# A change to a kernel

A Trainium2 kernel in raw Bass for eight cores. Each change is traced through the code before it is run; then its result is given, and at the end why.

## The inputs

From the reference program:

~~~python
kernel_name = 'mk_recurrent_d1_jaxref_1024_0486b5'
def setup_inputs(seed: int = 0):
    np.random.seed(seed)
    _w = jnp.asarray
    def _L0_attn_setup():
        import jax, jax.numpy as jnp
        import numpy as np
        NUM_HEADS = 16
        USE_MASKING = True
        NEG_INF = -1000000000.0
        key = jax.random.key(seed)
        k1, k2 = jax.random.split(key)
        B, S, D = (2, 2048, 1024)
        x = jax.random.normal(k1, (B, S, D), dtype=jnp.float32)
        qkv_weights = jax.random.normal(k2, (D, 3 * D), dtype=jnp.float32) * (1.0 / np.sqrt(D))
        return {'x': x, 'qkv_weights': qkv_weights}
    _L0_attn_in = _L0_attn_setup()
    def _L0_ffn_setup():
        import jax, jax.numpy as jnp
        import numpy as np
        B, S, IN, OUT = (4, 8192, 1024, 1024)
        EPS = 1e-06
        def _xla_quantized_matmul(x2d, weight_q, weight_scale):
            amax = jnp.max(jnp.abs(x2d), axis=-1, keepdims=True)
            x_scale = jnp.maximum(amax, EPS) / 127.0
            x_q = jnp.clip(jnp.round(x2d / x_scale), -128, 127).astype(jnp.int8)
            acc = jax.lax.dot_general(x_q, weight_q, (((1,), (1,)), ((), ())), preferred_element_type=jnp.int32)
            return acc.astype(jnp.float32) * x_scale * weight_scale[None, :]
        key = jax.random.key(seed)
        k1, k2, k3, k4 = jax.random.split(key, 4)
        x = jax.random.normal(k1, (B, S, IN), dtype=jnp.float32)
        weight_q = jax.random.randint(k2, (OUT, IN), -128, 128, dtype=jnp.int32).astype(jnp.int8)
        weight_scale = jax.random.uniform(k3, (OUT,), dtype=jnp.float32, minval=0.001, maxval=0.01)
        bias = jax.random.normal(k4, (OUT,), dtype=jnp.float32) * 0.01
        return {'x': x, 'weight_q': weight_q, 'weight_scale': weight_scale, 'bias': bias}
    _L0_ffn_in = _L0_ffn_setup()
    _d = {
        "L0_attn_x": _L0_attn_in["x"],
        "L0_attn_qkv_weights": _L0_attn_in["qkv_weights"],
        "L0_ffn_weight_q": _L0_ffn_in["weight_q"],
        "L0_ffn_weight_scale": _L0_ffn_in["weight_scale"],
        "L0_ffn_bias": _L0_ffn_in["bias"],
    }
    _x0 = _d["L0_attn_x"]
    _d["L0_attn_x"] = jax.random.normal(jax.random.fold_in(jax.random.key(seed), 1), (4, 4096, 1024), dtype=_x0.dtype)
    del _x0
    return _d
~~~

## The kernel

This version passes the check below. Parts that the changes do not touch are left out, as marked.

~~~python
import numpy as np
import ml_dtypes
import concourse.bass as bass
import concourse.mybir as mybir
from contextlib import ExitStack
from concourse.bass_utils import run_bass_kernel_spmd
F32 = mybir.dt.float32
BF16 = mybir.dt.bfloat16
I8 = mybir.dt.int8
AF = mybir.ActivationFunctionType
ALU = mybir.AluOpType
AX = mybir.AxisListType
D = 1024
DL = 512
NPAIR = 4
NH = 8
TC = 512
EPS_LN = 1e-5
EPS_Q = 1e-6
INV127 = 1.0 / 127.0
MAGIC = 12582912.0
NE = 6
NQ = 5
NX = 6
ORDER = (3, 0, 4, 1, 5, 2, 6, 7)
FFN = (0, 0, 4, 2, 5, 4, 7, 10)
LAG, HOLD = 3, 1
class Plan:
    def __init__(self, NT, NC):
        self.NT, self.NC = NT, NC
        self.seq = []
        self.units = [(c, h, w) for c in ORDER for h in range(NH) for w in range(2 * c + 2)]
        self.group = {(c, h): n for n, (c, h) in enumerate((c, h) for c in ORDER for h in range(NH))}
        self.ends = {}
        for u, (c, h, w) in enumerate(self.units):
            self.ends[c, h] = u
        self.first_part()
        self.second_part()
        self.residuals()
        self.place = {}
        count = {}
        for e in self.seq:
            key = self.ended(e) if e[0] in ("v", "q", "f") else e
            if key is None:
                continue
            for name in (e[0],) + (("gate",) if e[0] in ("gt", "gm", "out") else ()):
                self.place[name, key] = count.get(name, 0)
                count[name] = count.get(name, 0) + 1
        self.banks()
    @staticmethod
    def split(e):
        n = 3 if e[0] == "q" else 2
        return e[:n], e[n:] or None
    def ended(self, e):
        key, part = self.split(e)
        return key if part in (None, (1, 7)) else None
    def banks(self):
        self.bank, self.before = {}, {}
        last, turn = [None] * 4, 0
        for e in self.seq:
            if e[0] not in ("tr", "v", "q", "xt", "f"):
                continue
            key, part = self.split(e)
            if e[0] == "tr":
                at = (e[1] % 2,)
            elif e[0] in ("v", "q") and part is None:
                turn = 1 - turn
                at = (turn + 2 if key in self.soon else turn,)
            elif part in (None, (0, 0)):
                at = (0, 1)
            else:
                continue
            self.bank[key] = at[0]
            self.before[key] = sorted({last[b] for b in at if last[b]}, key=str)
            for b in at:
                last[b] = key
    def at(self, *key):
        return self.place[key[0], key]
    def pieces(self, u):
        c, h, w = self.units[u]
        if w < 2 * c:
            return ((2 * w, 0, 0), (2 * w + 1, 0, 512))
        if w == 2 * c:
            return ((4 * c, 0, 0), (4 * c + 3, 384, 128))
        return ((4 * c + 1, 128, 0), (4 * c + 2, 256, 256))
    def gate(self, *key):
        return self.place["gate", key]
    def token(self, n):
        return 4 * ORDER[n // 4 - 1] + n % 4
    def residuals(self):
        seq, self.added = [], []
        for e in self.seq:
            seq.append(e)
            if e == self.begun:
                seq.extend((("res", 0), ("res", 1)))
            if e[0] in ("gt", "out"):
                self.added.append(e)
                seq.append(("res", len(self.added) + 1))
        self.seq = [e for e in seq if e[0] != "res" or e[1] < len(self.added)]
    def first_part(self):
# ... lines 101 to 105 left out
        NV = 4 * ORDER[0] + 4
        over = min(NV, 20)
        soon = [(NT - over + over * j // NV, ("v", j)) for j in range(NV)]
        soon += [(max(NT - NPAIR + f, NV - 1), ("q", ORDER[0], f)) for f in range(NPAIR)]
        self.soon = {e for i, e in soon}
# ... lines 111 to 129 left out
    def fillers(self):
        NT, NC, NU = self.NT, self.NC, len(self.units)
        at = {x: n for n, x in enumerate(self.units)}
        groups = []
        def add(e, by, after=-1):
            if e not in self.soon:
                groups.append({"e": e, "w": 0.45 if e[0] == "xt" else 2.0, "by": by, "after": after})
        for m, c in enumerate(ORDER):
            for f in range(NPAIR):
                before = NPAIR * m + f - NQ
                after = self.ends[ORDER[before // NPAIR], 2 * (before % NPAIR) + 1] if before >= 0 else -1
                add(("q", c, f), min(at[c, 2 * f, 0] - 5, at[c, 0, 2 * c + 1] if f else NU), after)
            if c > max(ORDER[:m], default=-1):
                for j in range(4 * max(ORDER[:m], default=-1) + 4, 4 * c + 4):
                    add(("v", j), at[c, 0, j // 2 if j < 4 * c else 2 * c + (j % 4 in (1, 2))] - 12)
        dues = []
        for c, many in zip(ORDER, FFN):
            length = NH * (2 * c + 2) - (16 if c == ORDER[-1] else 0)
            dues += [at[c, 0, 0] + length * (j + 1) // many - 4 for j in range(many)]
        for n, by in enumerate(dues):
            add(("xt", n), by - 6)
            add(("f", n), by, self.ends[self.token(n) // 4, NH - 1] + LAG if n >= 4 else -1)
        groups.sort(key=lambda g: g["by"])
        return groups
    def second_part(self):
        NT, NC, units, seq = self.NT, self.NC, self.units, self.seq
        NU = len(units)
        room = [1.0 if w < 2 * c else 0.2 for c, h, w in units]
        groups = self.fillers()
        have = set(self.soon)
        open_group = []
        later = []
        gated = set()
        outs = []
        now = {"u": -1, "end": -9, "steps": 0}
        def fire(item):
# ... lines 166 to 176 left out
            if kind == "pq":
                after(99, 2, "xtq", n)
        def after(steps, upto, kind, n):
            later.append((now["steps"] + steps, now["u"] + upto, (kind, n)))
        def later_due():
            for item in list(later):
                if item in later and (item[0] <= now["steps"] or item[1] <= now["u"]):
                    fire(item)
        def all_later(kinds):
            while any(it[2][0] in kinds for it in later):
                fire(next(it for it in later if it[2][0] in kinds))
        def flush():
            while outs and len(gated) == 4:
                seq.append(("out", outs.pop(0)))
        def prepare(n):
            if n + 1 < NT:
                after(0, 1, "pl", n + 1)
            if n < NT:
                after(0, 1, "pn", n)
                after(3, 4, "pm", n)
                after(10, 7, "pq", n)
        def begin(g):
            groups.remove(g)
            e = g["e"]
            if e[0] != "xt":
                open_group.extend(e + (half, k) for half in (0, 1) for k in range(8))
            else:
                all_later(("pl", "pn", "pm", "pq"))
                seq.append(e)
                now["end"] = now["u"]
                prepare(e[1] + 1)
        def step():
            e = open_group.pop(0)
            key, part = self.split(e)
            if e[0] == "f" and part == (0, 7):
                all_later(("th", "gate"))
            seq.append(e)
            now["steps"] += 1
            if part == (1, 7):
                have.add(key)
                now["end"] = now["u"]
                if e[0] == "f":
                    after(2, 4, "th", e[1])
                    after(6, 7, "gate", e[1])
        def pace(u):
            most = 0.0
            w = 0.125 * len(open_group)
            r, v = 0.0, u
            for g in groups:
                while v < g["by"] and v < NU:
                    r += room[v]
                    v += 1
                w += g["w"]
                most = max(most, w / max(r, 0.5))
            return most
        def may(g, u):
            if g["e"][0] in ("xt", "f"):
                first = next(h for h in groups if h["e"][0] in ("xt", "f"))
                if first is not g or g["e"][0] == "xt" and any(
                        it[2][0] in ("pq", "xtq") for it in later):
                    return False
            if now["end"] > u - 2:
                return False
            return g["after"] < u
        def demand(e):
            while e not in have:
                if open_group:
                    step()
                else:
                    begin(next(g for g in groups if g["e"] == e))
        def av(u):
            c, h, w = units[u]
            if h == 0:
                for jb, o, base in self.pieces(u):
                    demand(("v", jb))
            seq.append(("av", u))
            if w == 2 * c + 1:
                for f in range(NPAIR):
                    demand(("q", c, f))
                seq.append(("no", self.group[c, h]))
                if c == ORDER[-1] and h % 2:
                    outs.append(h // 2)
                    flush()
# ... lines 260 to 262 left out
        pend = []
        credit = 0.0
        for u, (c, h, w) in enumerate(units):
            now["u"] = u
            demand(("q", c, h // 2))
            seq.append(("sc", u))
            pend.append(u)
            while len(pend) > LAG and not (units[pend[0]][2] == 0 and len(pend) <= LAG + HOLD):
                av(pend.pop(0))
            credit += room[u] * pace(u)
            held = any(units[v][2] == 2 * units[v][0] + 1 for v in pend[:1])
            if not held:
                later_due()
            while credit > 0.0:
                if open_group:
                    credit -= 0.125
                    step()
                    if not held:
                        later_due()
                    continue
# ... lines 283 to 299 left out
def build_program(S=4096):
    NT = S // 128
    NC = S // TC
    G = S // 64
    plan = Plan(NT, NC)
    units = plan.units
    chunk_head = {n: ch for ch, n in plan.group.items()}
    nc = bass.Bass("TRN2", target_bir_lowering=False)
    x_h = nc.dram_tensor("x", [S, D], F32, kind="ExternalInput").ap()
    xr_h = nc.dram_tensor("xr", [S, DL], F32, kind="ExternalInput").ap()
    wq_h = nc.dram_tensor("wq", [D, DL], F32, kind="ExternalInput").ap()
    wk_h = nc.dram_tensor("wk", [D, DL], F32, kind="ExternalInput").ap()
    wv_h = nc.dram_tensor("wv", [D, DL], F32, kind="ExternalInput").ap()
    w8_h = nc.dram_tensor("w8", [D, DL], I8, kind="ExternalInput").ap()
    wsc_h = nc.dram_tensor("wsc", [DL], F32, kind="ExternalInput").ap()
    bia_h = nc.dram_tensor("bia", [DL], F32, kind="ExternalInput").ap()
    idb_h = nc.dram_tensor("idb", [128, 128], BF16, kind="ExternalInput").ap()
    out_h = nc.dram_tensor("out", [S, DL], F32, kind="ExternalOutput").ap()
    stack = ExitStack()
    def sb(name, shape, dt, st=stack):
        return st.enter_context(nc.sbuf_tensor(name, shape, dt))
    def ps(name, shape, dt):
        return stack.enter_context(nc.psum_tensor(name, shape, dt))
    def sem(name):
        return stack.enter_context(nc.semaphore(name))
    kT = sb("kT", [128, 4 * G, 64], BF16)
    v_aug = sb("v_aug", [128, NT, 8, 65], BF16)
# ... lines 327 to 330 left out
    idb = sb("idb_s", [128, 128], BF16)
# ... lines 332 to 339 left out
    xsc = sb("xsc", [128, NT], F32)
    linv = [sb(f"linv{i}", [128, 4], F32) for i in range(2)]
    wscB = sb("wscB", [128, DL], F32)
# ... lines 343 to 351 left out
    eT = [sb(f"eT{i}", [128, 1024], BF16) for i in range(NE)]
    x2 = [sb(f"x2_{i}", [128, D], F32) for i in range(2)]
    xqb = sb("xqb", [128, D], BF16)
    xqT = [sb(f"xqT{i}", [128, 8, 128], BF16) for i in range(2)]
    gB = sb("gB", [128, 4, DL], BF16)
    oS = [sb(f"oS{i}", [128, 4, 65], F32) for i in range(2)]
    z1 = sb("z1", [128, DL], F32)
    th = sb("th", [128, DL], F32)
    xres = [sb(f"xres{i}", [128, 512], F32) for i in range(2)]
    att = [xnT[:, c, :, :].rearrange("p k n -> p (k n)").bitcast(F32).rearrange(
        "p (t n) -> p t n", t=4) for c in range(NC)]
    sT = [ps(f"sT{i}", [128, 1024], F32) for i in range(2)]
    O = ps("O", [128, 2, 512], F32)
    pm = ps("pm", [128, 2, 512], F32)
    pmb = pm[:].bitcast(BF16)
    s_wk = [sem(f"wk_in{j}") for j in range(4)]
    s_wv, s_wq, s_w8 = (sem(n) for n in ("wv_in", "wq_in", "w8_in"))
    s_wkc = [sem("act_wk"), sem("pool_wk")]
    s_cst, s_id, s_st = sem("const_in"), sem("ident_in"), sem("out_at")
    s_x = [sem(f"x_in{i}") for i in range(NX)]
# ... lines 372 to 378 left out
    s_tr, s_xT, s_k, s_sca = sem("pe_tr"), sem("act_xnT"), sem("pe_k"), sem("dve_scatter")
    s_v, s_q, s_xt, s_f = (sem("pe_" + n) for n in ("v", "q", "xt", "ffn"))
    s_vev, s_qev, s_xqT, s_fev = (sem("dve_" + n) for n in ("v", "q", "xqT", "z"))
    s_pn, s_pmx, s_pq1, s_pq = sem("pool_xn"), sem("dve_max"), sem("dve_quant1"), sem("dve_quant")
    s_z, s_th, s_gt1, s_gate = sem("pool_z"), sem("act_tanh"), sem("dve_gate1"), sem("dve_gate")
    s_sc, s_exp, s_msk, s_av = sem("pe_scores"), sem("act_exp"), sem("pool_mask"), sem("pe_av")
    s_O, s_li, s_att, s_res = sem("dve_O"), sem("dve_linv"), sem("dve_att"), sem("pool_out")
    s_half1 = sem("pe_half")
    def weights(dst, src):
        return dict(out=dst[:], in_=src.rearrange("(kk p) f -> p kk f", p=128))
    def rows(h, c, P):
        return h[TC * c:TC * c + TC, 128 * P:128 * P + 128].rearrange("(t p) d -> p t d", p=128)
    def qplace(c, f):
        n = NPAIR * ORDER.index(c) + f
        return n % NQ, n // NQ
    def out_of_bank(key):
        return {"tr": s_xT, "v": s_vev, "q": s_qev, "xt": s_xqT, "f": s_fev}[key[0]], plan.at(*key) + 1
# ... lines 396 to 399 left out
    def staged(j):
        return wkst[j // 2][:, 2 * (j % 2):2 * (j % 2) + 2, :]
    def psum(key):
        b = plan.bank[key]
        return O[:, b - 2, :] if b >= 2 else pm[:, b, :]
    def sync_program(s):
        for e in plan.seq:
            if e[0] == "wk":
                for j in range(4):
                    s.dma_start(out=staged(j), in_=wk_h[256 * j:256 * j + 256, :].rearrange(
                        "(kk p) f -> p kk f", p=128)).then_inc(s_wk[j], 16)
            elif e[0] == "load":
                i = e[1]
                if i >= NX:
                    s.wait_ge(s_xn[i % 2], (i - NX) // 2 + 1)
                s.dma_start(out=xst[i % NX][:], in_=x_h[128 * i:128 * i + 128, :]).then_inc(s_x[i % NX], 16)
            elif e[0] == "pl":
                n, i = e[1], plan.token(e[1])
                if n < 2:
                    s.wait_ge(s_k, NT)
                else:
                    s.wait_ge(s_pq, n - 1)
                s.dma_start(out=x2[n % 2][:], in_=x_h[128 * i:128 * i + 128, :]).then_inc(s_x2[n % 2], 16)
            elif e[0] == "res":
                m = e[1]
                src, n = plan.added[m]
                if m >= 2:
                    s.wait_ge(s_res, m - 1)
                if src == "gt":
                    i = plan.token(n)
                    s.dma_start(out=xres[m % 2][:], in_=xr_h[128 * i:128 * i + 128, :]).then_inc(s_xr[m % 2], 16)
                else:
                    s.dma_start(out=xres[m % 2][:].rearrange("p (t d) -> p t d", t=4),
                                in_=rows(xr_h, ORDER[-1], n)).then_inc(s_xr[m % 2], 16)
            elif e[0] == "q" and plan.ended(e):
                c, f = e[1:3]
                p, n = qplace(c, f)
                s.wait_ge(s_qev, plan.at("q", c, f) + 1)
                for r in (0, 64):
                    s.dma_start(out=qT[64 - r:128 - r, 1, p, :], in_=qT[r:r + 64, 0, p, :]).then_inc(s_qsw[p], 16)
            elif e[0] == "gt":
                i = plan.token(e[1])
                s.wait_ge(s_res, plan.added.index(e) + 1)
                s.dma_start(out=out_h[128 * i:128 * i + 128, :], in_=att[i // 4][:, i % 4, :]).then_inc(s_st, 16)
            elif e[0] == "out":
                c, P = ORDER[-1], e[1]
                s.wait_ge(s_res, plan.added.index(e) + 1)
                s.dma_start(out=rows(out_h, c, P), in_=att[c][:, :, 128 * P:128 * P + 128]).then_inc(s_st, 16)
        s.wait_ge(s_st, 16 * NT)
    def pool_program(g):
        g.memset(nhalf[:], -0.5).then_inc(s_half, 1)
        for e in plan.seq:
# ... lines 452 to 484 left out
                g.wait_ge(s_x2[n % 2], 16 * (n // 2 + 1))
                g.tensor_scalar(x2[n % 2][:], x2[n % 2][:], rstd[:, i:i + 1], nmr[:, i:i + 1],
                                ALU.mult, ALU.add).then_inc(s_pn, 1)
            elif e[0] == "f" and e[2:] == (1, 7):
                g.wait_ge(s_fev, e[1] + 1)
                g.tensor_tensor(z1[:], z1[:], biaB[:], ALU.add).then_inc(s_z, 1)
            elif e[0] == "sc" and e[1] in masked:
                u = e[1]
                (jb, o, base), (jb2, o2, base2) = plan.pieces(u)
                apart = base2 + o2 - base - o
                dg = eT[u % NE][:, base + o:base + o + 2 * apart].rearrange(
                    "p (b n) -> p b n", b=2)[:, :, 0:128]
                g.wait_ge(s_exp, u + 1)
                g.affine_select(dg, dg, [[0, 2], [1, 128]], ALU.is_ge, 0.0, base=0,
                                channel_multiplier=-1).then_inc(s_msk, 1)
            elif e[0] in ("gt", "out"):
# ... lines 501 to 507 left out
                g.wait_ge(s_xr[m % 2], 16 * (m // 2 + 1))
                g.wait_ge(s_gate, plan.gate(*e) + 1)
                g.tensor_tensor(a, a, r, ALU.add).then_inc(s_res, 1)
    def vector_program(v):
        v.memset(v_aug[:, :, :, 64:65], 2.0).then_inc(s_ones, 1)
        for e in plan.seq:
            if e[0] == "stats":
# ... lines 515 to 527 left out
            elif e[0] == "pm":
                n = e[1]
                col = slice(n, n + 1)
                v.wait_ge(s_pn, n + 1)
                v.reduce_max(amx[:, col], x2[n % 2][:], AX.X, apply_absolute_value=True).then_inc(s_pmx, 1)
                v.wait_ge(s_pmx, 4 * n + 1)
                v.tensor_scalar_max(amx[:, col], amx[:, col], EPS_Q).then_inc(s_pmx, 1)
                v.wait_ge(s_pmx, 4 * n + 2)
                v.tensor_scalar_mul(xsc[:, col], amx[:, col], INV127)
                v.reciprocal(qinv[:, col], amx[:, col]).then_inc(s_pmx, 1)
                v.wait_ge(s_pmx, 4 * n + 3)
                v.tensor_scalar_mul(qinv[:, col], qinv[:, col], 127.0).then_inc(s_pmx, 1)
            elif e[0] == "pq":
# ... lines 541 to 545 left out
                if n >= 1:
                    v.wait_ge(s_xt, n)
                v.tensor_scalar_sub(xqb[:], x2[n % 2][:], MAGIC).then_inc(s_pq, 1)
            elif e[0] == "xt":
                n = e[1]
                v.wait_ge(s_xt, n + 1)
                v.tensor_copy(xqT[n % 2][:].rearrange("p k (r t) -> p r k t", r=2),
                              pmb[:, :, 0:512].rearrange("p r (k t) -> p r k t", k=8)).then_inc(s_xqT, 1)
            elif e[0] == "v" and plan.ended(e):
                key, part = plan.split(e)
                i = e[1]
                v.wait_ge(s_v, plan.at(*key) + 1)
                if part is None:
                    v.tensor_copy(v_aug[:, i, :, 0:64], psum(key).rearrange(
                        "p (h e) -> p h e", h=8)).then_inc(s_vev, 1)
                else:
                    v.tensor_copy(v_aug[:, i, :, 0:64].rearrange("p (g h) e -> p g h e", g=2),
                                  pm[:, :, 0:256].rearrange("p g (h e) -> p g h e", h=4)).then_inc(s_vev, 1)
            elif e[0] == "q" and plan.ended(e):
                key, part = plan.split(e)
                to = qT[:, 0, qplace(*key[1:])[0], :]
                v.wait_ge(s_q, plan.at(*key) + 1)
                if part is None:
                    v.tensor_copy(to, psum(key)).then_inc(s_qev, 1)
                else:
                    v.tensor_copy(to.rearrange("p (g n) -> p g n", g=2), pm[:, :, 0:256]).then_inc(s_qev, 1)
            elif e[0] == "f" and plan.ended(e):
                n = e[1]
                v.wait_ge(s_f, n + 1)
                if n == 0:
                    v.wait_ge(s_cst, 32)
                else:
                    v.wait_ge(s_gate, plan.gate("gt" if n > 4 else "gm", n - 1) + 1)
                v.scalar_tensor_tensor(z1[:].rearrange("p (g n) -> p g n", g=2), pm[:, :, 0:256],
                                       xsc[:, n:n + 1], wscB[:].rearrange("p (g n) -> p g n", g=2),
                                       ALU.mult, ALU.mult).then_inc(s_fev, 1)
            elif e[0] == "gt":
                n, i = e[1], plan.token(e[1])
                c, j = i // 4, i % 4
                v.wait_ge(s_th, n + 1)
                v.scalar_tensor_tensor(th[:], th[:], 1.0, z1[:], ALU.add, ALU.mult).then_inc(s_gt1, 1)
                v.wait_ge(s_gt1, plan.at(*e) + 1)
                v.wait_ge(s_att, plan.group[c, NH - 1] + 1)
                v.tensor_tensor(att[c][:, j, :], att[c][:, j, :], th[:], ALU.mult).then_inc(s_gate, 1)
            elif e[0] == "gm":
                n = e[1]
# ... lines 592 to 594 left out
            elif e[0] == "no":
                n = e[1]
                c, h = chunk_head[n]
                v.wait_ge(s_av, plan.ends[c, h] + 1)
                v.reduce_sum(oS[n % 2][:].rearrange("p t e -> p (t e)"),
                             O[:, :, 0:260].rearrange("p r n -> p n r"), AX.X).then_inc(s_O, 1)
                v.wait_ge(s_O, n + 1)
                v.reciprocal(linv[n % 2][:], oS[n % 2][:, :, 64]).then_inc(s_li, 1)
                v.wait_ge(s_li, n + 1)
                if h == 0:
                    v.wait_ge(s_q, 1 + max(plan.at("q", c, f) for f in range(NPAIR)))
                    v.wait_ge(s_v, 1 + max(plan.at("v", 4 * c + j) for j in range(4)))
                v.tensor_tensor(att[c][:, :, 64 * h:64 * h + 64], oS[n % 2][:, :, 0:64],
                                linv[n % 2][:].unsqueeze(2).to_broadcast([128, 4, 64]),
                                ALU.mult).then_inc(s_att, 1)
            elif e[0] == "out":
                P = e[1]
                a = att[ORDER[-1]][:, :, 128 * P:128 * P + 128]
                v.wait_ge(s_att, plan.group[ORDER[-1], 2 * P + 1] + 1)
                v.wait_ge(s_gate, plan.gate("gm", 3) + 1)
                v.tensor_tensor(a, a, gB[:, :, 128 * P:128 * P + 128], ALU.mult).then_inc(s_gate, 1)
    def scalar_program(a):
        a.dma_start(out=idb[:], in_=idb_h).then_inc(s_id, 16)
        a.wait_ge(s_half, 1)
        a.activation(warm[:], nhalf[:], AF.Identity)
        for e in plan.seq:
            if e[0] == "cast" and e[1] % 2 == 0:
                j = e[1]
                a.wait_ge(s_wk[j], 16)
                a.activation(Wk[:, 2 * j:2 * j + 2, :], staged(j), AF.Copy).then_inc(s_wkc[0], 1)
            elif e[0] == "cst":
                a.dma_start(out=wscB[:], in_=wsc_h.partition_broadcast(128)).then_inc(s_cst, 16)
                a.dma_start(out=biaB[:], in_=bia_h.partition_broadcast(128)).then_inc(s_cst, 16)
            elif e[0] == "norm" and e[1] % 2 == 0:
# ... lines 629 to 632 left out
                a.activation(xnb[i % 3][:], xst[i % NX][:], AF.Identity, bias=nmr[:, i:i + 1],
                             scale=rstd[:, i:i + 1]).then_inc(s_xn[0], 1)
            elif e[0] == "tr":
                i = e[1]
                c, j = i // 4, i % 4
                a.wait_ge(s_tr, i + 1)
                a.activation(xnT[:, c, :, 128 * j:128 * j + 128],
                             pmb[:, i % 2, :].rearrange("p (k f) -> p k f", k=8),
                             AF.Copy).then_inc(s_xT, 1)
            elif e[0] == "th":
                i = e[1]
                a.wait_ge(s_z, i + 1)
                a.activation(th[:], z1[:], AF.Tanh, scale=0.5).then_inc(s_th, 1)
            elif e[0] == "sc":
                u = e[1]
                (jb, o, base), (jb2, o2, base2) = plan.pieces(u)
                used = slice(base + o, base2 + 512)
                a.wait_ge(s_sc, u + 1)
                a.activation(eT[u % NE][:, used], sT[u % 2][:, used], AF.Exp, scale=0.125).then_inc(s_exp, 1)
    def tensor_program(t):
        def wait_out(key):
            sem_out, count = out_of_bank(key)
            t.wait_ge(sem_out, count)
        def bank_free(key):
            for x in plan.before[key]:
                wait_out(x)
        def half_rows(part, group, left, right, done):
            half, k = part
            if half == 1 and k == 0:
                t.wait_ge(s_half1, 2 * group + 2)
            for r in (0, 1):
                g = r ^ half
                ins = t.matmul(pm[:, g, 0:256], left[64 * r:64 * r + 64],
                               right[64 * r:64 * r + 64, 256 * g:256 * g + 256],
                               start=(half == 0 and k == 0), stop=(half == 1 and k == 7),
                               skip_group_check=True)
                if half == 0 and k == 7:
                    ins.then_inc(s_half1, 1)
            if half == 1 and k == 7:
                ins.then_inc(done, 1)
        halves = 0
        exps = 0
        for e in plan.seq:
            if e[0] == "tr":
                i = e[1]
                pv = pmb[:, i % 2, :]
                if i == 0:
                    t.wait_ge(s_id, 16)
                bank_free(e)
                t.wait_ge(s_xn[i % 2], i // 2 + 1)
                for k in range(8):
                    ins = t.transpose(pv[:, 128 * k:128 * k + 128],
                                      xnb[i % 3][:, 128 * k:128 * k + 128], idb[:])
                ins.then_inc(s_tr, 1)
            elif e[0] == "kk":
                i = e[1]
                c, j = i // 4, i % 4
                if i >= 4:
                    t.wait_ge(s_sca, i - 3)
                t.wait_ge(s_xT, i + 1)
                for m in (0, 1):
                    for k in range(8):
                        if i == 0 and m == 0 and k % 2 == 0:
                            t.wait_ge(s_wkc[k // 2 % 2], k // 4 + 1)
                        for h in (0, 1):
                            ins = t.matmul(
                                kbank(i)[64 * h:64 * h + 64, 256 * m:256 * m + 256],
                                xnT[:, c, k, 128 * j + 64 * m:128 * j + 64 * m + 64],
                                Wk[:, k, 256 * h:256 * h + 256], start=(k == 0), stop=(k == 7))
                ins.then_inc(s_k, 1)
            elif e[0] == "xt":
                n = e[1]
                bank_free(e)
                t.wait_ge(s_pq, n + 1)
                for k in range(8):
                    for r in (0, 1):
                        ins = t.transpose(pmb[:, r, 64 * k:64 * k + 64],
                                          xqb[64 * r:64 * r + 64, 128 * k:128 * k + 128],
                                          idb[64 * r:64 * r + 64, 64 * r:64 * r + 64])
                ins.then_inc(s_xt, 1)
            elif e[0] in ("v", "q", "f"):
                key, part = plan.split(e)
                if part in (None, (0, 0)):
                    bank_free(key)
                    if key == ("v", 0):
                        t.wait_ge(s_wv, 16)
                    elif key == ("q", ORDER[0], 0):
                        t.wait_ge(s_wq, 16)
                    elif e[0] == "f":
                        if e[1] == 0:
                            t.wait_ge(s_w8, 16)
                        wait_out(("xt", e[1]))
                    halves += part is not None
                if e[0] == "v":
                    i = e[1]
                    operands = [(xnT[:, i // 4, k, 128 * (i % 4):128 * (i % 4) + 128], Wv[:, k, :])
                                for k in range(8)]
                elif e[0] == "q":
                    c, f = key[1:]
                    operands = [(Wq[:, k, 128 * f:128 * f + 128], xnT[:, c, k, :]) for k in range(8)]
                else:
                    operands = [(xqT[e[1] % 2][:, k, :], w8s[:, k, :]) for k in range(8)]
                done = {"v": s_v, "q": s_q, "f": s_f}[e[0]]
                if part is None:
                    for k, (left, right) in enumerate(operands):
                        ins = t.matmul(psum(key), left, right, start=(k == 0), stop=(k == 7))
                    ins.then_inc(done, 1)
                else:
                    half_rows(part, halves - 1, *operands[part[1]], done)
            elif e[0] == "sc":
                u = e[1]
                c, h, w = units[u]
                p, n = qplace(c, h // 2)
                if u == 0:
                    t.wait_ge(s_sca, NT)
                if u >= 2 and u - 1 > exps:
                    t.wait_ge(s_exp, u - 1)
                    exps = u - 1
                if w == 0 and h % 2 == 0:
                    t.wait_ge(s_qsw[p], 32 * n + 32)
                for jb, o, base in plan.pieces(u):
                    r = jb % 2
                    at = 32 * h + 2 * (jb // 2)
                    ins = t.matmul(sT[u % 2][:, base + o:base + 512],
                                   kT[64 * r:64 * r + 64, at:at + 2, :].rearrange("p a m -> p (a m)"),
                                   qT[64 * r:64 * r + 64, int(r != h % 2), p, o:512], start=True, stop=True)
                ins.then_inc(s_sc, 1)
            elif e[0] == "av":
                u = e[1]
# ... lines 762 to 764 left out
                elif u + 1 > exps:
                    t.wait_ge(s_exp, u + 1)
                    exps = u + 1
                if u == 0:
                    t.wait_ge(s_ones, 1)
                    for key in sorted(plan.soon):
                        wait_out(key)
                elif w == 0:
                    t.wait_ge(s_O, plan.group[c, h])
                if h == 0:
                    t.wait_ge(s_vev, 1 + max(plan.at("v", jb) for jb, o, base in plan.pieces(u)))
                for jb, o, base in plan.pieces(u):
                    for it in range(o // 128, 4):
                        for r in (0, 1):
                            ins = t.matmul(
                                O[:, r, 65 * it:65 * it + 65],
                                eT[u % NE][64 * r:64 * r + 64, base + 128 * it:base + 128 * it + 128],
                                v_aug[64 * r:64 * r + 64, jb, h, :],
                                start=(jb == 0 and it == 0), stop=(jb == 4 * c + min(it, 2)),
                                skip_group_check=True)
                ins.then_inc(s_av, 1)
    def kbank(i):
        return sT[i // 2 % 2][:, 512 * (i % 2):512 * (i % 2) + 512]
    with nc.Block() as block:
        @block.sync
        def _(s):
            sync_program(s)
        @block.gpsimd
        def _(g):
            pool_program(g)
        @block.vector
        def _(v):
            vector_program(v)
        @block.scalar
        def _(s):
            scalar_program(s)
        @block.tensor
        def _(t):
            tensor_program(t)
    stack.close()
    return nc
_NC_CACHE = {}
def _get_nc(S):
    if S not in _NC_CACHE:
        _NC_CACHE[S] = build_program(S)
    return _NC_CACHE[S]
def kernel(L0_attn_x, L0_attn_qkv_weights, L0_ffn_weight_q, L0_ffn_weight_scale,
           L0_ffn_bias):
    x = np.asarray(L0_attn_x)
    W = np.asarray(L0_attn_qkv_weights)
# ... lines 815 to 817 left out
    B, S, D_ = x.shape
# ... lines 819 to 823 left out
        b, half = c // 2, c % 2
# ... lines 825 to 840 left out
        b, half = c // 2, c % 2
# ... lines 842 to 844 left out
~~~

## The check

Each version is built for the chip and then run in the instruction-level simulator with its race detector on. The run must end, and the outputs must be finite and agree with the reference within bounds. A version can fail by a data race, a semaphore race, a deadlock, NaN or inf, wrong values, a read of memory that it has not written, or a refusal by the build. The simulator fills memory that was never written with NaN and refuses most reads of bytes that still belong to an earlier tile.

## Change 1, to the kernel above

~~~diff
--- before.py
+++ after.py
@@ -19,12 +19,13 @@
 EPS_Q = 1e-6
 INV127 = 1.0 / 127.0
 MAGIC = 12582912.0
-NE = 6
+NE = 7
+NS = 3
 NQ = 5
 NX = 6
 ORDER = (3, 0, 4, 1, 5, 2, 6, 7)
 FFN = (0, 0, 4, 2, 5, 4, 7, 10)
-LAG, HOLD = 3, 1
+LAG, HOLD = 3, 2
 class Plan:
     def __init__(self, NT, NC):
         self.NT, self.NC = NT, NC
@@ -50,10 +51,10 @@
     @staticmethod
     def split(e):
         n = 3 if e[0] == "q" else 2
-        return e[:n], e[n:] or None
+        return e[:n], e[n] if len(e) > n else None
     def ended(self, e):
         key, part = self.split(e)
-        return key if part in (None, (1, 7)) else None
+        return key if part in (None, 7) else None
     def banks(self):
         self.bank, self.before = {}, {}
         last, turn = [None] * 4, 0
@@ -62,18 +63,17 @@
                 continue
             key, part = self.split(e)
             if e[0] == "tr":
-                at = (e[1] % 2,)
-            elif e[0] in ("v", "q") and part is None:
+                b = e[1] % 2
+            elif part is None and e[0] != "xt":
                 turn = 1 - turn
-                at = (turn + 2 if key in self.soon else turn,)
-            elif part in (None, (0, 0)):
-                at = (0, 1)
+                b = turn + 2
+            elif part in (None, 0):
+                b = 0
             else:
                 continue
-            self.bank[key] = at[0]
-            self.before[key] = sorted({last[b] for b in at if last[b]}, key=str)
-            for b in at:
-                last[b] = key
+            self.bank[key] = b
+            self.before[key] = [last[b]] if last[b] else []
+            last[b] = key
     def at(self, *key):
         return self.place[key[0], key]
     def pieces(self, u):
@@ -133,7 +133,7 @@
         groups = []
         def add(e, by, after=-1):
             if e not in self.soon:
-                groups.append({"e": e, "w": 0.45 if e[0] == "xt" else 2.0, "by": by, "after": after})
+                groups.append({"e": e, "w": 0.45 if e[0] == "xt" else 1.76, "by": by, "after": after})
         for m, c in enumerate(ORDER):
             for f in range(NPAIR):
                 before = NPAIR * m + f - NQ
@@ -154,7 +154,7 @@
     def second_part(self):
         NT, NC, units, seq = self.NT, self.NC, self.units, self.seq
         NU = len(units)
-        room = [1.0 if w < 2 * c else 0.2 for c, h, w in units]
+        room = [1.0 if w < 2 * c else 0.6 for c, h, w in units]
         groups = self.fillers()
         have = set(self.soon)
         open_group = []
@@ -193,13 +193,13 @@
                 after(0, 1, "pl", n + 1)
             if n < NT:
                 after(0, 1, "pn", n)
-                after(3, 4, "pm", n)
-                after(10, 7, "pq", n)
+                after(2, 4, "pm", n)
+                after(5, 7, "pq", n)
         def begin(g):
             groups.remove(g)
             e = g["e"]
             if e[0] != "xt":
-                open_group.extend(e + (half, k) for half in (0, 1) for k in range(8))
+                open_group.extend(e + (k,) for k in range(8))
             else:
                 all_later(("pl", "pn", "pm", "pq"))
                 seq.append(e)
@@ -208,19 +208,19 @@
         def step():
             e = open_group.pop(0)
             key, part = self.split(e)
-            if e[0] == "f" and part == (0, 7):
+            if e[0] == "f" and part == 5:
                 all_later(("th", "gate"))
             seq.append(e)
             now["steps"] += 1
-            if part == (1, 7):
+            if part == 7:
                 have.add(key)
                 now["end"] = now["u"]
                 if e[0] == "f":
-                    after(2, 4, "th", e[1])
-                    after(6, 7, "gate", e[1])
+                    after(1, 4, "th", e[1])
+                    after(3, 7, "gate", e[1])
         def pace(u):
             most = 0.0
-            w = 0.125 * len(open_group)
+            w = 0.22 * len(open_group)
             r, v = 0.0, u
             for g in groups:
                 while v < g["by"] and v < NU:
@@ -267,15 +267,17 @@
             demand(("q", c, h // 2))
             seq.append(("sc", u))
             pend.append(u)
+            credit += room[u] * pace(u)
+            if u % 2 == 0 and u + 1 < NU:
+                continue
             while len(pend) > LAG and not (units[pend[0]][2] == 0 and len(pend) <= LAG + HOLD):
                 av(pend.pop(0))
-            credit += room[u] * pace(u)
-            held = any(units[v][2] == 2 * units[v][0] + 1 for v in pend[:1])
+            held = any(units[v][2] == 2 * units[v][0] + 1 for v in pend[:2])
             if not held:
                 later_due()
             while credit > 0.0:
                 if open_group:
-                    credit -= 0.125
+                    credit -= 0.22
                     step()
                     if not held:
                         later_due()
@@ -354,16 +356,15 @@
     xqb = sb("xqb", [128, D], BF16)
     xqT = [sb(f"xqT{i}", [128, 8, 128], BF16) for i in range(2)]
     gB = sb("gB", [128, 4, DL], BF16)
-    oS = [sb(f"oS{i}", [128, 4, 65], F32) for i in range(2)]
     z1 = sb("z1", [128, DL], F32)
     th = sb("th", [128, DL], F32)
     xres = [sb(f"xres{i}", [128, 512], F32) for i in range(2)]
     att = [xnT[:, c, :, :].rearrange("p k n -> p (k n)").bitcast(F32).rearrange(
         "p (t n) -> p t n", t=4) for c in range(NC)]
-    sT = [ps(f"sT{i}", [128, 1024], F32) for i in range(2)]
-    O = ps("O", [128, 2, 512], F32)
-    pm = ps("pm", [128, 2, 512], F32)
-    pmb = pm[:].bitcast(BF16)
+    sT = [ps(f"sT{i}", [128, 1024], F32) for i in range(NS)]
+    O = ps("O", [128, 512], F32)
+    pm = ps("pm", [128, 512], F32)
+    Ov = O[:, 0:260].rearrange("p (t e) -> p t e", e=65)
     s_wk = [sem(f"wk_in{j}") for j in range(4)]
     s_wv, s_wq, s_w8 = (sem(n) for n in ("wv_in", "wq_in", "w8_in"))
     s_wkc = [sem("act_wk"), sem("pool_wk")]
@@ -382,8 +383,7 @@
     s_pn, s_pmx, s_pq1, s_pq = sem("pool_xn"), sem("dve_max"), sem("dve_quant1"), sem("dve_quant")
     s_z, s_th, s_gt1, s_gate = sem("pool_z"), sem("act_tanh"), sem("dve_gate1"), sem("dve_gate")
     s_sc, s_exp, s_msk, s_av = sem("pe_scores"), sem("act_exp"), sem("pool_mask"), sem("pe_av")
-    s_O, s_li, s_att, s_res = sem("dve_O"), sem("dve_linv"), sem("dve_att"), sem("pool_out")
-    s_half1 = sem("pe_half")
+    s_li, s_att, s_res = sem("dve_linv"), sem("dve_att"), sem("pool_out")
     def weights(dst, src):
         return dict(out=dst[:], in_=src.rearrange("(kk p) f -> p kk f", p=128))
     def rows(h, c, P):
@@ -401,7 +401,9 @@
         return wkst[j // 2][:, 2 * (j % 2):2 * (j % 2) + 2, :]
     def psum(key):
         b = plan.bank[key]
-        return O[:, b - 2, :] if b >= 2 else pm[:, b, :]
+        return (pm[:], O[:], sT[2][:, 0:512], sT[2][:, 512:1024])[b]
+    def transposed(key):
+        return psum(key).bitcast(BF16).rearrange("p (k f) -> p k f", k=8)
     def sync_program(s):
         for e in plan.seq:
             if e[0] == "wk":
@@ -485,7 +487,7 @@
                 g.wait_ge(s_x2[n % 2], 16 * (n // 2 + 1))
                 g.tensor_scalar(x2[n % 2][:], x2[n % 2][:], rstd[:, i:i + 1], nmr[:, i:i + 1],
                                 ALU.mult, ALU.add).then_inc(s_pn, 1)
-            elif e[0] == "f" and e[2:] == (1, 7):
+            elif e[0] == "f" and plan.ended(e):
                 g.wait_ge(s_fev, e[1] + 1)
                 g.tensor_tensor(z1[:], z1[:], biaB[:], ALU.add).then_inc(s_z, 1)
             elif e[0] == "sc" and e[1] in masked:
@@ -549,26 +551,18 @@
             elif e[0] == "xt":
                 n = e[1]
                 v.wait_ge(s_xt, n + 1)
-                v.tensor_copy(xqT[n % 2][:].rearrange("p k (r t) -> p r k t", r=2),
-                              pmb[:, :, 0:512].rearrange("p r (k t) -> p r k t", k=8)).then_inc(s_xqT, 1)
+                v.tensor_copy(xqT[n % 2][:], transposed(e)).then_inc(s_xqT, 1)
             elif e[0] == "v" and plan.ended(e):
                 key, part = plan.split(e)
                 i = e[1]
                 v.wait_ge(s_v, plan.at(*key) + 1)
-                if part is None:
-                    v.tensor_copy(v_aug[:, i, :, 0:64], psum(key).rearrange(
-                        "p (h e) -> p h e", h=8)).then_inc(s_vev, 1)
-                else:
-                    v.tensor_copy(v_aug[:, i, :, 0:64].rearrange("p (g h) e -> p g h e", g=2),
-                                  pm[:, :, 0:256].rearrange("p g (h e) -> p g h e", h=4)).then_inc(s_vev, 1)
+                v.tensor_copy(v_aug[:, i, :, 0:64], psum(key).rearrange(
+                    "p (h e) -> p h e", h=8)).then_inc(s_vev, 1)
             elif e[0] == "q" and plan.ended(e):
                 key, part = plan.split(e)
                 to = qT[:, 0, qplace(*key[1:])[0], :]
                 v.wait_ge(s_q, plan.at(*key) + 1)
-                if part is None:
-                    v.tensor_copy(to, psum(key)).then_inc(s_qev, 1)
-                else:
-                    v.tensor_copy(to.rearrange("p (g n) -> p g n", g=2), pm[:, :, 0:256]).then_inc(s_qev, 1)
+                v.tensor_copy(to, psum(key)).then_inc(s_qev, 1)
             elif e[0] == "f" and plan.ended(e):
                 n = e[1]
                 v.wait_ge(s_f, n + 1)
@@ -576,8 +570,7 @@
                     v.wait_ge(s_cst, 32)
                 else:
                     v.wait_ge(s_gate, plan.gate("gt" if n > 4 else "gm", n - 1) + 1)
-                v.scalar_tensor_tensor(z1[:].rearrange("p (g n) -> p g n", g=2), pm[:, :, 0:256],
-                                       xsc[:, n:n + 1], wscB[:].rearrange("p (g n) -> p g n", g=2),
+                v.scalar_tensor_tensor(z1[:], psum(("f", n)), xsc[:, n:n + 1], wscB[:],
                                        ALU.mult, ALU.mult).then_inc(s_fev, 1)
             elif e[0] == "gt":
                 n, i = e[1], plan.token(e[1])
@@ -596,15 +589,12 @@
                 n = e[1]
                 c, h = chunk_head[n]
                 v.wait_ge(s_av, plan.ends[c, h] + 1)
-                v.reduce_sum(oS[n % 2][:].rearrange("p t e -> p (t e)"),
-                             O[:, :, 0:260].rearrange("p r n -> p n r"), AX.X).then_inc(s_O, 1)
-                v.wait_ge(s_O, n + 1)
-                v.reciprocal(linv[n % 2][:], oS[n % 2][:, :, 64]).then_inc(s_li, 1)
+                v.reciprocal(linv[n % 2][:], Ov[:, :, 64]).then_inc(s_li, 1)
                 v.wait_ge(s_li, n + 1)
                 if h == 0:
                     v.wait_ge(s_q, 1 + max(plan.at("q", c, f) for f in range(NPAIR)))
                     v.wait_ge(s_v, 1 + max(plan.at("v", 4 * c + j) for j in range(4)))
-                v.tensor_tensor(att[c][:, :, 64 * h:64 * h + 64], oS[n % 2][:, :, 0:64],
+                v.tensor_tensor(att[c][:, :, 64 * h:64 * h + 64], Ov[:, :, 0:64],
                                 linv[n % 2][:].unsqueeze(2).to_broadcast([128, 4, 64]),
                                 ALU.mult).then_inc(s_att, 1)
             elif e[0] == "out":
@@ -637,8 +627,7 @@
                 c, j = i // 4, i % 4
                 a.wait_ge(s_tr, i + 1)
                 a.activation(xnT[:, c, :, 128 * j:128 * j + 128],
-                             pmb[:, i % 2, :].rearrange("p (k f) -> p k f", k=8),
-                             AF.Copy).then_inc(s_xT, 1)
+                             transposed(e), AF.Copy).then_inc(s_xT, 1)
             elif e[0] == "th":
                 i = e[1]
                 a.wait_ge(s_z, i + 1)
@@ -648,7 +637,7 @@
                 (jb, o, base), (jb2, o2, base2) = plan.pieces(u)
                 used = slice(base + o, base2 + 512)
                 a.wait_ge(s_sc, u + 1)
-                a.activation(eT[u % NE][:, used], sT[u % 2][:, used], AF.Exp, scale=0.125).then_inc(s_exp, 1)
+                a.activation(eT[u % NE][:, used], sT[u % NS][:, used], AF.Exp, scale=0.125).then_inc(s_exp, 1)
     def tensor_program(t):
         def wait_out(key):
             sem_out, count = out_of_bank(key)
@@ -656,32 +645,17 @@
         def bank_free(key):
             for x in plan.before[key]:
                 wait_out(x)
-        def half_rows(part, group, left, right, done):
-            half, k = part
-            if half == 1 and k == 0:
-                t.wait_ge(s_half1, 2 * group + 2)
-            for r in (0, 1):
-                g = r ^ half
-                ins = t.matmul(pm[:, g, 0:256], left[64 * r:64 * r + 64],
-                               right[64 * r:64 * r + 64, 256 * g:256 * g + 256],
-                               start=(half == 0 and k == 0), stop=(half == 1 and k == 7),
-                               skip_group_check=True)
-                if half == 0 and k == 7:
-                    ins.then_inc(s_half1, 1)
-            if half == 1 and k == 7:
-                ins.then_inc(done, 1)
-        halves = 0
         exps = 0
         for e in plan.seq:
             if e[0] == "tr":
                 i = e[1]
-                pv = pmb[:, i % 2, :]
+                pv = transposed(e)
                 if i == 0:
                     t.wait_ge(s_id, 16)
                 bank_free(e)
                 t.wait_ge(s_xn[i % 2], i // 2 + 1)
                 for k in range(8):
-                    ins = t.transpose(pv[:, 128 * k:128 * k + 128],
+                    ins = t.transpose(pv[:, k, :],
                                       xnb[i % 3][:, 128 * k:128 * k + 128], idb[:])
                 ins.then_inc(s_tr, 1)
             elif e[0] == "kk":
@@ -705,14 +679,11 @@
                 bank_free(e)
                 t.wait_ge(s_pq, n + 1)
                 for k in range(8):
-                    for r in (0, 1):
-                        ins = t.transpose(pmb[:, r, 64 * k:64 * k + 64],
-                                          xqb[64 * r:64 * r + 64, 128 * k:128 * k + 128],
-                                          idb[64 * r:64 * r + 64, 64 * r:64 * r + 64])
+                    ins = t.transpose(transposed(e)[:, k, :], xqb[:, 128 * k:128 * k + 128], idb[:])
                 ins.then_inc(s_xt, 1)
             elif e[0] in ("v", "q", "f"):
                 key, part = plan.split(e)
-                if part in (None, (0, 0)):
+                if part in (None, 0):
                     bank_free(key)
                     if key == ("v", 0):
                         t.wait_ge(s_wv, 16)
@@ -722,7 +693,6 @@
                         if e[1] == 0:
                             t.wait_ge(s_w8, 16)
                         wait_out(("xt", e[1]))
-                    halves += part is not None
                 if e[0] == "v":
                     i = e[1]
                     operands = [(xnT[:, i // 4, k, 128 * (i % 4):128 * (i % 4) + 128], Wv[:, k, :])
@@ -733,27 +703,28 @@
                 else:
                     operands = [(xqT[e[1] % 2][:, k, :], w8s[:, k, :]) for k in range(8)]
                 done = {"v": s_v, "q": s_q, "f": s_f}[e[0]]
-                if part is None:
-                    for k, (left, right) in enumerate(operands):
-                        ins = t.matmul(psum(key), left, right, start=(k == 0), stop=(k == 7))
+                for k in range(8) if part is None else (part,):
+                    ins = t.matmul(psum(key), *operands[k], start=(k == 0), stop=(k == 7))
+                if plan.ended(e):
                     ins.then_inc(done, 1)
-                else:
-                    half_rows(part, halves - 1, *operands[part[1]], done)
             elif e[0] == "sc":
                 u = e[1]
                 c, h, w = units[u]
                 p, n = qplace(c, h // 2)
                 if u == 0:
                     t.wait_ge(s_sca, NT)
-                if u >= 2 and u - 1 > exps:
-                    t.wait_ge(s_exp, u - 1)
-                    exps = u - 1
+                if u == NS - 1:
+                    for key in sorted(plan.soon):
+                        wait_out(key)
+                if u >= NS and u - NS + 1 > exps:
+                    t.wait_ge(s_exp, u - NS + 1)
+                    exps = u - NS + 1
                 if w == 0 and h % 2 == 0:
                     t.wait_ge(s_qsw[p], 32 * n + 32)
                 for jb, o, base in plan.pieces(u):
                     r = jb % 2
                     at = 32 * h + 2 * (jb // 2)
-                    ins = t.matmul(sT[u % 2][:, base + o:base + 512],
+                    ins = t.matmul(sT[u % NS][:, base + o:base + 512],
                                    kT[64 * r:64 * r + 64, at:at + 2, :].rearrange("p a m -> p (a m)"),
                                    qT[64 * r:64 * r + 64, int(r != h % 2), p, o:512], start=True, stop=True)
                 ins.then_inc(s_sc, 1)
@@ -767,21 +738,16 @@
                     exps = u + 1
                 if u == 0:
                     t.wait_ge(s_ones, 1)
-                    for key in sorted(plan.soon):
-                        wait_out(key)
                 elif w == 0:
-                    t.wait_ge(s_O, plan.group[c, h])
+                    t.wait_ge(s_att, plan.group[c, h])
                 if h == 0:
                     t.wait_ge(s_vev, 1 + max(plan.at("v", jb) for jb, o, base in plan.pieces(u)))
                 for jb, o, base in plan.pieces(u):
                     for it in range(o // 128, 4):
-                        for r in (0, 1):
-                            ins = t.matmul(
-                                O[:, r, 65 * it:65 * it + 65],
-                                eT[u % NE][64 * r:64 * r + 64, base + 128 * it:base + 128 * it + 128],
-                                v_aug[64 * r:64 * r + 64, jb, h, :],
-                                start=(jb == 0 and it == 0), stop=(jb == 4 * c + min(it, 2)),
-                                skip_group_check=True)
+                        ins = t.matmul(O[:, 65 * it:65 * it + 65],
+                                       eT[u % NE][:, base + 128 * it:base + 128 * it + 128],
+                                       v_aug[:, jb, h, :], start=(jb == 0 and it == 0),
+                                       stop=(jb == 4 * c + min(it, 2)), skip_group_check=True)
                 ins.then_inc(s_av, 1)
     def kbank(i):
         return sT[i // 2 % 2][:, 512 * (i % 2):512 * (i % 2) + 512]
~~~

### Trace

1. Hunks in order.
   - Constants: NE 6→7, new NS=3, HOLD 1→2.
   - `split`/`ended`: the part becomes an integer 0..7.
   - `banks`: one bank per key. Bank 0 is pm, 1 is O, 2 and 3 are the halves of sT[2].
   - Fillers and pacing: weights, `after` distances, eight steps per group, `all_later` at part 5, no av on even u, `held` over `pend[:2]`.
   - Allocation: oS gone, sT three of [128,1024], O and pm one bank each, `Ov` new; s_O and s_half1 gone.
   - `psum`, `transposed`, Pool's test through `plan.ended`.
   - DVE evacuations of xt, v, q, f and "no".
   - ACT's tr copy and exp index.
   - PE: `half_rows` gone; tr, xt, v/q/f, sc and av rewritten.

2. Space. PSUM per partition: sT 3·4096 = 12288 bytes, O 2048, pm 2048, in all 16384, which is the 8 banks exactly. In SBUF eT grows by 2048 bytes and oS gives back 2·1040 = 2080, so the total shrinks by 32 bytes.

3. Does `split` agree with the emitted tuples? `e + (k,)` gives ("f",n,k) and ("q",c,f,k); `e[n]` is k, and 0 passes `part in (None, 0)`. "xt" and "tr" have length 2, so part None. `ended` gives the key only for 7 or None, and `plan.ended(e)` gates both PE's `then_inc(done, 1)` and the DVE and Pool branches. One increment per group matches `place`.

4. Bank reuse.
   - Bank 0: even tr, then xt and part-0 groups. `before[key] = [last[b]]` names the previous tenant, and `bank_free` waits for its evacuation (s_xT, s_xqT, s_vev, s_qev or s_fev). Groups cannot interleave: `demand` begins one only when `open_group` is empty, and the printed filler loop steps an open group first.
   - Bank 1 (O): odd tr, then av. Is the last odd tr evacuated before av 0? PE runs `t.wait_ge(s_xT, i + 1)` for each kk, and sc 0 waits `s_sca >= NT`, which needs every kk. PE has therefore seen every tr copied out.
   - Banks 2, 3: the soon keys alternate, each waiting for its predecessor. sc at u == 2 is the first unit on sT[2], and there PE waits for every soon key. The wait moved from av 0 to the place that now needs it. sT[0] and sT[1] are the kbanks, covered by s_sca at u=0.

5. Score buffers. At u=3 PE waits s_exp ≥ 1, so exp 0 has read sT[0]. At u=100 it waits for 98, so exp 97 is done, and 97%3 = 100%3 = 1. The `exps` cache only skips values already waited for. ACT reads `sT[u % NS]`, the same index. The two pieces of a unit use different 64-row tiles but bases on either side of 512, so no two row tiles share a bank: for w=2c, columns 0..512 and 512..640; for w=2c+1, 128..512 and 512..768.

6. eT ring. exp u waits only for s_sc ≥ u+1, so av(u−7) must precede sc(u) on PE. After an odd u, `pend` holds at most 5 (first unit w==0), otherwise 3. Take u=9 leaving 5..9. sc 10 makes six and continues; sc 11 makes seven, the oldest being 5. The eTs live are 5..11, seven distinct slots, and slot 11%7 = 4 belonged to unit 4, whose av was issued. NE=7 is exactly enough. The Trainium skill states that matmuls complete in program order, so sc's increment implies that av's reads are over. Each head has 2c+2 units, an even number, so NU is even and the final u is odd and is not skipped; the drain lies in lines left out.

7. Accumulation in O. Before, two 64-row matmuls filled two banks that `reduce_sum` added; now one 128-row contraction gives the same sum. `start=(jb == 0 and it == 0)` is the first matmul of a head and clears the bank's bits; it=1..3 at jb=0 find clear bits and overwrite, as the Trainium skill's PSUM page describes. Every head begins with piece (0,0,0), c=0 included. Columns 0..260 fit the bank.

8. Does the next head overwrite O while DVE reads it? "no" now reads O twice: `reciprocal(linv, Ov[:, :, 64])` and the `tensor_tensor`. The new wait is `t.wait_ge(s_att, plan.group[c, h])`. For head group 1 it needs 1, incremented by the last read of group 0. The removed s_O guarded only the reduce; the guard moved with the last read. The `tensor_tensor` has one PSUM input (Ov) and one SBUF input (linv), and s_li orders linv. That suits the rule of one PSUM tensor input for VectorE.

9. Can that longer hold deadlock? For h==0 "no" waits for s_q and s_v of its chunk. `av` demands those q groups before appending ("no", …), and the v blocks were demanded through the head's avs. They precede it on PE, and the next head's av comes after. The hold closes no cycle.

10. Could "gt" reach DVE before the "no" it needs? f(n≥4) has after = E+3 with E the chunk's last unit, so it starts at u ≥ E+4, odd since E is odd. At E+4 avs run before the filler loop. With c=0, pend E−1..E+4 has six entries: E−1 pops (6>5), then E pops (5>3). With larger c, pend E..E+4 pops E. So "no" is in the sequence first. `all_later(("th", "gate"))` at part 5 precedes part 7, whose evacuation waits for the gate of f n−1. th is due no later than gate (1 against 3 steps, 4 against 7 units). The body of `fire` is left out.

11. Quantised activations. PE's xt makes eight 128×128 transposes of xqb into pm as bf16, one full bank; the copy to xqT[n%2] has shape [128,8,128] on both sides. pm(2,4) and pq(5,7) keep their order, and `begin` for xt forces pending ones first. xqT slot reuse: dues within a chunk are at least about 11 apart against a lead of 6, so xt(n+2) follows f(n). f waits `wait_out(("xt", n))`.

12. Shapes and leftovers. q and v copies are 512 wide on both sides; f's `scalar_tensor_tensor` takes [128,512] PSUM with SBUF wscB and the xsc column. Printed uses of s_O, s_half1, oS, pmb and `halves` are all deleted; lines left out cannot be searched, and no changed hunk falls in them.

13. Weighing. No fault was found on any printed path. The riskiest new access is DVE's second read of O in "no" against the next head's clearing matmul, closed by `t.wait_ge(s_att, plan.group[c, h])`; next is the eT ring, with no slack but enough. The remaining doubt is the unseen parts of `fire` and the filler tail. The forecast is a pass.

Verdict before the run: it passes the check (chance of passing: 87 in 100).

### Result

The version passed the check.

## Why change 1 passed

A near version deadlocked:

~~~text
DeadlockException: Deadlock detected!
simulate(): machine quiescent with 5 timeline(s) still parked — deadlock:
  Core 0: ACT is stuck at I-2682 (EventSemaphore, just before kernel.py:634): pool_z (Sem152) is 0 and must be >= 1. Nothing found on this core adds to it.
  Core 0: DVE is stuck at I-1402 (EventSemaphore, just before kernel.py:586): act_tanh (Sem153) is 0 and must be >= 1. ACT I-2683 (Activation, kernel.py:634) would add 1, but comes 1 instruction after I-2682, where ACT is stuck; 31 more instructions would add to it.
[cut]
~~~

From that version to this one:

~~~diff
--- before.py
+++ after.py
@@ -488,5 +488,5 @@
                 g.tensor_scalar(x2[n % 2][:], x2[n % 2][:], rstd[:, i:i + 1], nmr[:, i:i + 1],
                                 ALU.mult, ALU.add).then_inc(s_pn, 1)
-            elif e[0] == "f" and e[2:] == (1, 7):
+            elif e[0] == "f" and plan.ended(e):
                 g.wait_ge(s_fev, e[1] + 1)
                 g.tensor_tensor(z1[:], z1[:], biaB[:], ALU.add).then_inc(s_z, 1)
~~~

The change re-encodes the steps of a projection group. `open_group.extend(e + (k,) for k in range(8))` now emits ("f", n, k), where the old form carried a half and a k. Every consumer that recognises the last step must follow. The easiest to miss is Pool's bias add. It did not use `ended`; it compared `e[2:] == (1, 7)`, which no new tuple can equal, since the last step now gives (7,).

The near version kept that comparison. Pool then skips every bias add together with its `then_inc(s_z, 1)`. The message shows it: ACT waits for pool_z, which is 0 and must be 1, and "Nothing found on this core adds to it". DVE is parked on act_tanh, which the ACT instruction one after the stuck wait would raise. A required 1 belongs to feed-forward block 0, so DVE's wait is likely in the "gm" branch, whose body is left out.

The passing line, `elif e[0] == "f" and plan.ended(e):`, agrees with `return key if part in (None, 7) else None`. It is true once per block, after which Pool waits for `s_fev` and raises `s_z`. The deciding rule comes from the code and the message: a wait needs an increment that is actually emitted.

On a chip. No chip run of this version is shown, and a pass in the simulator leaves that open.

The trace in hindsight. Step 3 decided it: it tied Pool's branch to `plan.ended(e)` and to the integer part, though it did not single out Pool's old literal as the place most easily missed.

Step 6 is false in "Take u=9 leaving 5..9" and in the seven live units drawn from it; its bound "`pend` holds at most 5" is true but never reached. Every head starts at an even u and avs run only after odd u, so a held list has even length, at most 4. After u=9 it is 7, 8, 9. Before the avs at most six units are live, so "NE=7 is exactly enough" is false: one slot is spare. Step 13 repeats this as "no slack".

The pass settles, for the simulator, the doubt over the unseen part of `fire` and the filler tail.

To carry over. When a change re-encodes the tuples of a shared plan, check every engine's test for the last step, above all literal comparisons that bypass the common helper. One that no longer matches silently drops an increment that another engine waits for.
